# A change to a kernel

A Trainium2 kernel in raw Bass. Each change is traced through the code before it is run; then its result is given, and at the end why.

## The inputs

The reference program's inputs, by name, type and shape:

~~~text
x: float32 [12500, 64]
src: int32 [400000]
dst: int32 [400000]
edge_attr_32: float32 [400000, 32]
L0_gnn_W1: float32 [96, 64]
L0_gnn_b1: float32 [64]
L0_gnn_g1: float32 [64]
L0_gnn_be1: float32 [64]
L0_gnn_W2: float32 [64, 64]
L0_gnn_b2: float32 [64]
L0_gnn_Wu: float32 [128, 64]
L0_gnn_bu: float32 [64]
L0_gnn_gn: float32 [64]
L0_gnn_bn: float32 [64]
L1_gnn_W1: float32 [64, 256]
L1_gnn_b1: float32 [256]
L1_gnn_W2: float32 [256, 64]
L1_gnn_b2: float32 [64]
~~~

## The kernel

This version passes the check below. Parts that the changes do not touch are left out, as marked.

~~~python
import concourse.bass as bass
from concourse import mybir
from contextlib import ExitStack
def build_gnn(nc, x, src, dst, edge_t, W1, b1, g1, be1, W2, b2, Wu, bu, gn, bn, M1, c1, M2, c2, out):
    f32, i32 = mybir.dt.float32, mybir.dt.int32
    ALU = mybir.AluOpType
    ACT = mybir.ActivationFunctionType
    X = mybir.AxisListType.X
    EPS = 1e-5
    N, F = x.shape
    ED = edge_t.shape[1]
    BLOCKS, BC = src.shape[1], src.shape[2]
    EB = 128 * BC
    UN = 5
    ROUNDS = BLOCKS // UN
    WIN = 64
    WINDOWS = -(-N // WIN)
    H = M1.shape[1]
    HS = H // 128
    TP = max(t for t in range(1, 129) if N % t == 0)
    T = N // TP
    Q = 4
    CH = 20 if T % 20 == 0 else Q
    CHUNKS = T // CH
    BQ = CH // Q
    PAIRS = -(-BC // 2)
    assert BLOCKS % UN == 0 and T % CH == 0 and CH % Q == 0 and F == 64 and ED == 32 and TP * Q <= 512
    ctx = ExitStack()
    with ctx:
        def sb(name, shape, dt=f32):
            return ctx.enter_context(nc.sbuf_tensor(name, shape, dt))
        def sem(name):
            return ctx.enter_context(nc.semaphore(name))
        ptab = nc.dram_tensor("layer0_rows", (N, F), f32, kind="Internal").ap()
        htab = nc.dram_tensor("layer1_rows", (N, F), f32, kind="Internal").ap()
# ... lines 36 to 39 left out
        rel_all = sb("rel_all", [128, BLOCKS, BC])
# ... lines 41 to 58 left out
        ones = sb("ones", [1, 128])
        iot = sb("iot", [128, 128], i32)
        ident = sb("ident", [128, 128])
        wint = sb("wint", [128, BC, WIN], i32)
        winf = sb("winf", [128, BC, WIN])
        wbase = sb("wbase", [128, 1])
        xc = sb("xc", [TP, CH, F])
        sqc = sb("sqc", [TP, CH, F])
        hpad = sb("hpad", [TP, CH, 2 * F])
        stat = sb("stat", [TP, 4, CH])
        prow = sb("prow", [TP, CH, F])
        hid = sb("hid", [128, HS, Q * TP])
        cols = sb("cols", [128, 2, Q * TP])
        idx = sb("idx", [128, UN, BC], i32)
        ea = sb("ea", [ED, UN, EB])
        gat = sb("gat", [128, UN, 2 * PAIRS, F])
        oh = sb("oh", [128, UN, BC, WIN])
        sq = sb("sq", [128, 2, BC, F])
        st = sb("st", [128, 2, 2, BC])
        hT = sb("hT", [128, UN, PAIRS * 128])
        msg = sb("msg", [128, UN, BC, F])
        reln = sb("reln", [128, BC])
        zp = [ctx.enter_context(nc.psum_tensor(f"zp{i}", [128, 512], f32)) for i in range(2)]
        tp = [ctx.enter_context(nc.psum_tensor(f"tp{i}", [128, 512], f32)) for i in range(2)]
        mp = [ctx.enter_context(nc.psum_tensor(f"mp{i}", [128, 512], f32)) for i in range(2)]
        ag = [ctx.enter_context(nc.psum_tensor(f"ag{i}", [128, 512], f32)) for i in range(2)]
        x_t = x.rearrange("(t p) f -> p t f", p=TP)
        out_t = out.rearrange("(t p) f -> p t f", p=TP)
        ptab_t = ptab.rearrange("(t p) f -> p t f", p=TP)
        htab_t = htab.rearrange("(t p) f -> p t f", p=TP)
        def bcast(a, n):
            return a.unsqueeze(2).broadcast_to([a.shape[0], a.shape[1], n])
        def per_tile(a, n):
            return a.unsqueeze(1).broadcast_to([a.shape[0], n, a.shape[1]])
        NORM = 15
        def wait(eng, semaphore, value):
            if not isinstance(value, int) or value > 0:
                eng.wait_ge(semaphore, value)
        def repeated(eng, count, body):
            body(0)
            with eng.Fori(1, count) as g:
                body(g)
        turns = {}
        def wait_alone(eng, name):
            if name not in turns:
                turns[name] = sem(f"turns_of_{name}")
            eng.sem_inc(turns[name], 1)
        RSTD = 12
        def rstd(v, total, y, t, step, base):
            yi, ti = y.bitcast(i32), t.bitcast(i32)
            v.tensor_scalar(total, total, 1.0 / F, EPS, ALU.mult, ALU.add).then_inc(step, 1)
            v.wait_ge(step, base + 1)
            v.tensor_scalar(ti, total.bitcast(i32), 1, None, ALU.logical_shift_right).then_inc(step, 1)
            v.wait_ge(step, base + 2)
            v.tensor_scalar(yi, ti, -1.0, float(0x5F3759DF), ALU.mult, ALU.add).then_inc(step, 1)
            for k in range(3):
                v.wait_ge(step, base + 3 + 3 * k)
                v.scalar_tensor_tensor(t, y, -0.5, y, ALU.mult, ALU.mult).then_inc(step, 1)
                v.wait_ge(step, base + 4 + 3 * k)
                v.tensor_tensor(t, t, total, ALU.mult).then_inc(step, 1)
                v.wait_ge(step, base + 5 + 3 * k)
                v.scalar_tensor_tensor(y, t, 1.5, y, ALU.add, ALU.mult).then_inc(step, 1)
            v.wait_ge(step, base + 12)
        s_w = sem("weights_loaded")
        s_i = sem("edges_loaded")
        s_x = sem("x_loaded")
        s_iota = sem("iota_ready")
        s_const = sem("constants_ready")
        s_dstep = sem("setup_vector_steps")
        s_bp = sem("bases_broadcast")
        s_wt = sem("worst_transposed")
        s_cen = sem("centred")
# ... lines 131 to 140 left out
        WL = 16 * 19
        with nc.Block() as block:
            @block.sync
            def _(sp):
                sp.dma_start(xs[:, :, :], x_t).then_inc(s_x, 16)
                sp.dma_start(dst_all[:, :, :], dst).then_inc(s_i, 16)
                sp.dma_start(src_all[:, :, :], src).then_inc(s_i, 16)
                sp.dma_start(w1n[F:2 * F, :], W1[0:F, :]).then_inc(s_w, 16)
                sp.dma_start(w1e[:, :], W1[F:F + ED, :]).then_inc(s_w, 16)
                sp.dma_start(b1r[:, :], b1.unsqueeze(0)).then_inc(s_w, 16)
                sp.dma_start(wu[:, :], Wu).then_inc(s_w, 16)
                sp.dma_start(m1[:, :], M1).then_inc(s_w, 16)
                sp.dma_start(m2[:, :, :], M2.rearrange("(h p) f -> p h f", p=128)).then_inc(s_w, 16)
                for h in range(HS):
                    sp.dma_start(c1col[:, h:h + 1], c1[h * 128:(h + 1) * 128].unsqueeze(1)).then_inc(s_w, 16)
                for k in range(2):
                    sp.dma_start(gcol[k * F:(k + 1) * F, 0:1], g1.unsqueeze(1)).then_inc(s_w, 16)
                    sp.dma_start(gcol[k * F:(k + 1) * F, 1:2], be1.unsqueeze(1)).then_inc(s_w, 16)
                for k, row in enumerate((b2, bu, gn, bn, c2)):
                    sp.dma_start(rows[:, k, :], row.unsqueeze(0)).then_inc(s_w, 16)
                sp.wait_ge(s_const, 1)
                for k in range(2):
                    sp.dma_start(w2d[k * F:(k + 1) * F, k * F:(k + 1) * F], W2).then_inc(s_w, 16)
                def chunk(g):
                    wait(sp, s_prc, BQ * g + BQ)
                    sp.dma_start(ptab_t[:, bass.ds(g * CH, CH), :], prow[:, :, :]).then_inc(s_ps, 16)
                repeated(sp, CHUNKS, chunk)
                sp.wait_ge(s_ps, 16 * CHUNKS)
                sp.wait_ge(s_i, 32)
            @block.gpsimd
            def _(pool):
                pool.iota(iot[:, :], [[1, 128]], base=0, channel_multiplier=-1).then_inc(s_iota, 1)
                pool.iota(wint[:, :, :], [[0, BC], [1, WIN]], base=0, channel_multiplier=0).then_inc(s_iota, 1)
                def chunk(g):
                    for q in range(BQ):
                        wait(pool, s_cp, BQ * g + q + 1)
                        pool.tensor_copy(cT[:, bass.ds(g * (CH * TP) + q * Q * TP, Q * TP)],
                                         cols[:, q % 2, :]).then_inc(s_cT, 1)
                repeated(pool, CHUNKS, chunk)
            @block.vector
            def _(v):
                v.memset(w2d[:, :], 0.0).then_inc(s_const, 1)
                v.memset(ones[:, :], 1.0).then_inc(s_const, 1)
                v.memset(hpad[:, :, 0:F], 0.0).then_inc(s_const, 1)
                v.memset(gat[:, :, :, :], 0.0).then_inc(s_const, 1)
                v.memset(cT[:, N:N + WIN + 64], 0.0).then_inc(s_const, 1)
                v.wait_ge(s_iota, 2)
                v.tensor_scalar(ident[:, :], iot[:, :], 0.0, None, ALU.is_equal).then_inc(s_const, 1)
                v.tensor_copy(winf[:, :, :], wint[:, :, :]).then_inc(s_const, 1)
                v.wait_ge(s_w, WL)
                for k, w in enumerate((w1n[F:2 * F, :], w1e[:, :], b1r[:, :])):
                    p = w.shape[0]
                    lo = F if k == 0 else 0
                    m = wmean[lo:lo + p, k:k + 1]
                    v.tensor_reduce(m, w, X, ALU.add).then_inc(s_dstep, 1)
                    v.wait_ge(s_dstep, 3 * k + 1)
                    v.tensor_scalar(m, m, 1.0 / F, None, ALU.mult).then_inc(s_dstep, 1)
                    v.wait_ge(s_dstep, 3 * k + 2)
                    v.tensor_scalar(w, w, m, None, ALU.subtract).then_inc(s_dstep, 1)
                for c in range(BC):
                    v.tensor_copy(b2rep[:, c, :], rows[:, 0, :]).then_inc(s_const, 1)
                v.wait_ge(s_x, 16)
                def chunk(g):
                    xg = xs[:, bass.ds(g * CH, CH), :]
                    v.tensor_reduce(stat[:, 0, :], xg, X, ALU.add).then_inc(s_norm, 1)
                    wait(v, s_norm, NORM * g + 1)
                    v.tensor_scalar(stat[:, 1, :], stat[:, 0, :], 1.0 / F, None, ALU.mult).then_inc(s_norm, 1)
                    wait(v, s_norm, NORM * g + 2)
                    wait(v, s_pad, g)
                    v.tensor_tensor(xc[:, :, :], xg, bcast(stat[:, 1, :], F), ALU.subtract).then_inc(s_cen, 1)
                    wait(v, s_sqd, g + 1)
                    v.tensor_reduce(stat[:, 2, :], sqc[:, :, :], X, ALU.add).then_inc(s_norm, 1)
                    wait(v, s_norm, NORM * g + 3)
                    rstd(v, stat[:, 2, :], stat[:, 3, :], stat[:, 0, :], s_norm, NORM * g + 3)
                    wait(v, s_cen, 2 * g + 1)
                    v.tensor_tensor(xc[:, :, :], xc[:, :, :], bcast(stat[:, 3, :], F), ALU.mult).then_inc(s_cen, 1)
                repeated(v, CHUNKS, chunk)
                v.wait_ge(s_i, 32)
                v.tensor_copy(base_int[:, :], dst_all[0:1, :, 0]).then_inc(s_dstep, 1)
                v.tensor_copy(base_row[:, :], dst_all[0:1, :, 0]).then_inc(s_dstep, 1)
                for k in range(0, BLOCKS, 512):
                    n = min(512, BLOCKS - k)
                    v.wait_ge(s_bp, k // 512 + 1)
                    v.tensor_tensor(rel_all[:, k:k + n, :], dst_all[:, k:k + n, :],
                                    bcast(ag[k // 512][:, 0:n], BC), ALU.subtract).then_inc(s_dstep, 1)
                nb = 11 + -(-BLOCKS // 512)
                v.wait_ge(s_dstep, nb)
# ... lines 228 to 230 left out
                v.wait_ge(s_dstep, nb + 2)
                v.tensor_scalar(worst[:, 0:1], worst[:, 0:1], float(WIN - 1), None, ALU.subtract).then_inc(s_dstep, 1)
                v.tensor_scalar(worst[:, 1:2], worst[:, 1:2], -1.0, None, ALU.mult).then_inc(s_dstep, 1)
                v.wait_ge(s_dstep, nb + 4)
                v.tensor_tensor(worst[:, 2:3], worst[:, 0:1], worst[:, 1:2], ALU.max).then_inc(s_dstep, 1)
                v.wait_ge(s_wt, 1)
                v.tensor_reduce(worst_row[:, :], zp[0][0:1, 0:128], X, ALU.max).then_inc(s_dstep, 1)
                v.wait_ge(s_dstep, nb + 6)
                v.tensor_scalar(flag[:, :], worst_row[:, :], 0.0, None, ALU.is_gt).then_inc(s_dstep, 1)
                v.wait_ge(s_bp, 1 + -(-BLOCKS // 512))
                v.tensor_copy(gb[:, :, :], zp[1][:, 0:2 * F].rearrange("p (k f) -> p k f", k=2)).then_inc(s_dstep, 1)
            @block.scalar
            def _(a):
                a.wait_ge(s_const, 7)
                def chunk(g):
                    wait(a, s_cen, 2 * g + 1)
                    a.activation(sqc[:, :, :], xc[:, :, :], ACT.Square).then_inc(s_sqd, 1)
                    wait(a, s_cen, 2 * g + 2)
                    wait(a, s_padfree, g + 1)
                    a.activation(hpad[:, :, F:2 * F], xc[:, :, :], ACT.Relu).then_inc(s_pad, 1)
                    for q in range(BQ):
                        wait(a, s_tr, BQ * g + q + 1)
                        wait(a, s_cT, BQ * g + max(q - 1, 0))
                        a.activation(cols[:, q % 2, :], tp[q % 2][:, 0:Q * TP], ACT.Copy).then_inc(s_cp, 1)
                        wait(a, s_pr, BQ * g + q + 1)
                        if q == 0:
                            wait(a, s_ps, 16 * g)
                        a.activation(prow[:, q * Q:(q + 1) * Q, :],
                                     mp[q % 2][0:TP, 0:Q * F].rearrange("p (t f) -> p t f", t=Q),
                                     ACT.Copy).then_inc(s_prc, 1)
                repeated(a, CHUNKS, chunk)
            @block.tensor
            def _(pe):
                pe.sem_inc(s_padfree, 1)
                pe.wait_ge(s_const, 7)
                pe.wait_ge(s_dstep, 9)
                def chunk(g):
# ... lines 268 to 290 left out
                pe.wait_ge(s_dstep, 11 + -(-BLOCKS // 512) + 5)
                pe.transpose(zp[0][0:1, 0:128], worst[:, 2:3], ident[:, :]).then_inc(s_wt, 1)
        def gather(pool, table, n, j, done):
            for c in range(BC):
                pool.indirect_dma_start(
                    out=gat[:, j, c, :], out_offset=None, in_=table[:, :],
                    in_offset=bass.IndirectOffsetOnAxis(ap=idx[:, j, c:c + 1], axis=0)).then_inc(done, 16)
        def edge_products(pe, j):
            for c in range(BC):
                mm = pe.matmul(zp[j % 2][:, c * F:(c + 1) * F], ea[:, j, c * 128:(c + 1) * 128], w1e[:, :],
                               start=True, stop=True)
            return mm
        def transposes(pe, j):
            for k in range(PAIRS):
                mm = pe.transpose(tp[j % 2][:, k * 128:(k + 1) * 128],
                                  gat[:, j, 2 * k:2 * k + 2, :].rearrange("p c f -> p (c f)"), ident[:, :])
            return mm
        def second_products(pe, j):
            o = mp[j % 2]
            pe.matmul(o[:, 0:BC * F], ones[:, :], b2rep[:, :, :].rearrange("o c f -> o (c f)"),
                      start=True, stop=False, skip_group_check=True)
            for k in range(BC // 2):
                mm = pe.matmul(o[:, k * 128:(k + 1) * 128], hT[:, j, k * 128:(k + 1) * 128], w2d[:, :],
                               start=False, stop=(k == PAIRS - 1), skip_group_check=True)
            if BC % 2:
                k = BC // 2
                mm = pe.matmul(o[:, k * 128:k * 128 + F], hT[0:F, j, k * 128:(k + 1) * 128],
                               w2d[0:F, 0:F], start=False, stop=True, skip_group_check=True)
            return mm
        def window_sums(pe, j, rows_of):
            for c in range(BC):
                mm = pe.matmul(ag[j % 2][0:F, 0:WIN], rows_of[:, c, :], oh[:, j, c, :],
                               start=(c == 0), stop=(c == BC - 1))
            return mm
        def one_hot(v, j, rel):
            return v.tensor_tensor(oh[:, j, :, :], winf[:, :, :], bcast(rel, WIN), ALU.is_equal)
        def block_of(t, n):
            return t[:, n, :] if isinstance(n, int) else t[:, bass.ds(n, 1), :].rearrange("p o c -> p (o c)")
        def edge_of(n):
            return edge_t[n, :, :] if isinstance(n, int) else edge_t[bass.ds(n, 1), :, :].rearrange("o k e -> (o k) e")
        def indices(a, n, j):
            return a.activation(idx[:, j, :], block_of(src_all, n), ACT.Copy)
        def add_sums(v, n, j):
            b = v.value_load(base_int[0:1, bass.ds(n, 1)], min_val=0, max_val=N)
            to = cT[0:F, bass.ds(b, WIN)]
            return v.tensor_tensor(to, to, ag[j % 2][0:F, 0:WIN], ALU.add)
        def before(j):
            return 1 if j == 0 else 2
        def lagged(r, j, lag):
            r2, j2 = r + (j - lag) // UN, (j - lag) % UN
            return r2, j2, r2 * UN + j2
        def there(n):
            return not isinstance(n, int) or 0 <= n < BLOCKS
        def rounds(eng, step, lag, lead=1):
            for j in range(lead * UN):
                step(j // UN, j % UN)
            with eng.Fori(lead, ROUNDS - 1) as r:
                for j in range(UN):
                    step(r, j)
            for j in range(UN + lag):
                step(ROUNDS - 1, j)
        def flagged(eng):
            return eng.value_load(flag[0:1, 0:1], min_val=0, max_val=1)
        g_idx = sem("l0_index_ready")
        g_ea = [sem(f"l0_edges_loaded{j}") for j in range(UN)]
        g_gat = [sem(f"l0_rows_gathered{j}") for j in range(UN)]
        g_ep = sem("l0_edge_products")
        g_z = sem("l0_z_ready")
        g_sq = sem("l0_z_squared")
        g_red = sem("l0_squares_summed")
        g_rs = sem("l0_rstd_ready")
        g_n = sem("l0_z_normalised")
        g_t = sem("l0_z_transposed")
        g_h = sem("l0_hidden_ready")
        g_m = sem("l0_second_products")
        g_msg = sem("l0_messages_ready")
        g_oh = sem("l0_one_hot_ready")
        g_sum = sem("l0_window_summed")
        g_add = sem("l0_sums_added")
        with nc.Block() as block:
            @block.sync
            def _(sp):
                def step(r, j):
                    n = r * UN + j
                    wait(sp, g_ep, n - UN + 1)
                    sp.dma_start(ea[:, j, :], edge_of(n)).then_inc(g_ea[j], 16)
                with sp.If(flagged(sp) == 0):
                    rounds(sp, step, 0)
            @block.gpsimd
            def _(pool):
                def step(r, j):
                    n = r * UN + j
                    wait(pool, g_idx, n + 1)
                    wait(pool, g_t, n - UN + 1)
                    wait_alone(pool, "gpsimd")
                    gather(pool, ptab, n, j, g_gat[j])
                with pool.If(flagged(pool) == 0):
                    rounds(pool, step, 0)
            @block.tensor
            def _(pe):
                def step(r, j):
                    _, s, n = lagged(r, j, 1)
                    if there(n):
                        wait(pe, g_n, n + 1)
                        wait(pe, g_h, n + 1 - before(s))
                        transposes(pe, s).then_inc(g_t, 1)
                    _, s, n = lagged(r, j, 2)
                    if there(n):
                        wait(pe, g_h, n + 1)
                        wait(pe, g_msg, n + 1 - before(s))
                        second_products(pe, s).then_inc(g_m, 1)
                    q, s, n = lagged(r, j, -1)
                    if there(n):
                        wait(pe, g_ea[s], q * 16 + 16)
                        wait(pe, g_z, n + 1 - before(s))
                        edge_products(pe, s).then_inc(g_ep, 1)
                    _, s, n = lagged(r, j, 3)
                    if there(n):
                        wait(pe, g_msg, n + 1)
                        wait(pe, g_oh, n + 1)
                        wait(pe, g_add, n + 1 - before(s))
                        window_sums(pe, s, msg[:, s, :, :]).then_inc(g_sum, 1)
                with pe.If(flagged(pe) == 0):
                    pe.wait_ge(g_ea[0], 16)
                    edge_products(pe, 0).then_inc(g_ep, 1)
                    rounds(pe, step, 3)
            @block.scalar
            def _(a):
                def step(r, j):
                    _, s, n = lagged(r, j, 0)
                    if there(n):
                        wait(a, g_z, n + 1)
                        wait(a, g_red, n + 1 - before(s))
                        a.activation(sq[:, s % 2, :, :], gat[:, s, 0:BC, :], ACT.Square).then_inc(g_sq, 1)
                        if there(n + UN):
                            indices(a, n + UN, s).then_inc(g_idx, 1)
                    _, s, n = lagged(r, j, 1)
                    if there(n):
                        wait(a, g_t, n + 1)
                        wait(a, g_m, n + 1 - UN)
                        a.activation(hT[:, s, :], tp[s % 2][:, 0:PAIRS * 128], ACT.Silu,
                                     bias=gcol[:, 1:2], scale=gcol[:, 0:1]).then_inc(g_h, 1)
                    _, s, n = lagged(r, j, 2)
                    if there(n):
                        wait(a, g_m, n + 1)
                        wait(a, g_sum, n + 1 - UN)
                        a.activation(msg[:, s, :, :], mp[s % 2][:, 0:BC * F].rearrange("p (c f) -> p c f", c=BC),
                                     ACT.Silu).then_inc(g_msg, 1)
                with a.If(flagged(a) == 0):
                    for j in range(UN):
                        indices(a, j, j).then_inc(g_idx, 1)
                    rounds(a, step, 2, lead=2)
            @block.vector
            def _(v):
                def step(r, j):
                    q, s, n = lagged(r, j, 0)
                    z = gat[:, s, 0:BC, :]
                    if there(n):
                        wait(v, g_ep, n + 1)
                        wait(v, g_gat[s], q * (16 * BC) + 16 * BC)
                        v.tensor_tensor(z, zp[s % 2][:, 0:BC * F].rearrange("p (c f) -> p c f", c=BC), z,
                                        ALU.add).then_inc(g_z, 1)
                        wait(v, g_sum, n + 1 - UN)
                        one_hot(v, s, block_of(rel_all, n)).then_inc(g_oh, 1)
                    _, t, m = lagged(r, j, 4)
                    if there(m):
                        wait(v, g_sum, m + 1)
                        wait(v, g_add, m)
                        add_sums(v, m, t).then_inc(g_add, 1)
                    if there(n):
                        wait(v, g_sq, n + 1)
                        v.tensor_reduce(st[:, 0, 0, :], sq[:, s % 2, :, :], X, ALU.add).then_inc(g_red, 1)
                        wait(v, g_red, n + 1)
                        rstd(v, st[:, 0, 0, :], st[:, 1, 0, :], st[:, 0, 1, :], g_rs, n * RSTD)
                        v.tensor_tensor(z, z, bcast(st[:, 1, 0, :], F), ALU.mult).then_inc(g_n, 1)
                with v.If(flagged(v) == 0):
                    rounds(v, step, 4)
        def general(layer, table):
            def gsem(name):
                return sem(f"general{layer}_{name}")
            x_done, x_idx, x_ea, x_gat, x_ep = map(gsem, ("block_done", "index_ready", "edges_loaded", "rows_gathered", "edge_products"))
            x_z, x_sq, x_st, x_n, x_t = map(gsem, ("z_ready", "squared", "rstd_steps", "normalised", "transposed"))
            x_h, x_m, x_msg, x_rel, x_oh = map(gsem, ("hidden_ready", "second_products", "messages_ready", "window_steps", "one_hot_ready"))
            x_sum, x_add = map(gsem, ("window_summed", "sums_added"))
            def sync(sp):
                if layer == 0:
                    with sp.Fori(0, BLOCKS) as n:
                        sp.wait_ge(x_done, n + 1)
                        sp.dma_start(ea[:, 0, :], edge_of(n)).then_inc(x_ea, 16)
            def gpsimd(pool):
                with pool.Fori(0, BLOCKS) as n:
                    pool.wait_ge(x_idx, n + 1)
                    wait_alone(pool, "gpsimd")
                    gather(pool, table, n, 0, x_gat)
            def scalar(a):
                with a.Fori(0, BLOCKS) as n:
                    a.wait_ge(x_done, n + 1)
                    indices(a, n, 0).then_inc(x_idx, 1)
                    if layer == 0:
                        a.wait_ge(x_z, n + 1)
                        a.activation(sq[:, 0, :, :], gat[:, 0, 0:BC, :], ACT.Square).then_inc(x_sq, 1)
                        a.wait_ge(x_t, n + 1)
                        a.activation(hT[:, 0, :], tp[0][:, 0:PAIRS * 128], ACT.Silu,
                                     bias=gcol[:, 1:2], scale=gcol[:, 0:1]).then_inc(x_h, 1)
                        a.wait_ge(x_m, n + 1)
                        a.activation(msg[:, 0, :, :], mp[0][:, 0:BC * F].rearrange("p (c f) -> p c f", c=BC),
                                     ACT.Silu).then_inc(x_msg, 1)
            def tensor(pe):
                with pe.Fori(0, BLOCKS) as n:
                    if layer == 0:
                        pe.wait_ge(x_ea, 16 * n + 16)
                        pe.wait_ge(x_done, n + 1)
                        edge_products(pe, 0).then_inc(x_ep, 1)
                        pe.wait_ge(x_n, n + 1)
                        transposes(pe, 0).then_inc(x_t, 1)
                        pe.wait_ge(x_h, n + 1)
                        second_products(pe, 0).then_inc(x_m, 1)
                        pe.wait_ge(x_msg, n + 1)
                    else:
                        pe.wait_ge(x_gat, n * (16 * BC) + 16 * BC)
                    wait_alone(pe, "tensor")
                    with pe.Fori(0, WINDOWS) as w:
                        k = n * WINDOWS + w
                        pe.wait_ge(x_oh, k + 1)
                        pe.wait_ge(x_add, k + 1)
                        window_sums(pe, 0, msg[:, 0, :, :] if layer == 0 else gat[:, 0, 0:BC, :]).then_inc(x_sum, 1)
            def vector(v):
                v.sem_inc(x_done, 1)
                v.sem_inc(x_sum, 1)
                v.sem_inc(x_add, 1)
                with v.Fori(0, BLOCKS) as n:
                    v.memset(wbase[:, :], 0.0).then_inc(x_rel, 1)
                    if layer == 0:
                        v.wait_ge(x_ep, n + 1)
                        v.wait_ge(x_gat, n * (16 * BC) + 16 * BC)
                        z = gat[:, 0, 0:BC, :]
                        v.tensor_tensor(z, zp[0][:, 0:BC * F].rearrange("p (c f) -> p c f", c=BC), z,
                                        ALU.add).then_inc(x_z, 1)
                        v.wait_ge(x_sq, n + 1)
                        v.tensor_reduce(st[:, 0, 0, :], sq[:, 0, :, :], X, ALU.add).then_inc(x_st, 1)
                        v.wait_ge(x_st, n * (RSTD + 1) + 1)
                        rstd(v, st[:, 0, 0, :], st[:, 1, 0, :], st[:, 0, 1, :], x_st, n * (RSTD + 1) + 1)
                        v.tensor_tensor(z, z, bcast(st[:, 1, 0, :], F), ALU.mult).then_inc(x_n, 1)
                    with v.Fori(0, WINDOWS) as w:
                        k = n * WINDOWS + w
                        v.wait_ge(x_rel, k * 2 + n + 1)
                        v.tensor_scalar(reln[:, :], block_of(dst_all, n), wbase[:, :], None, ALU.subtract).then_inc(x_rel, 1)
                        v.wait_ge(x_rel, k * 2 + n + 2)
                        v.wait_ge(x_sum, k + 1)
                        one_hot(v, 0, reln[:, :]).then_inc(x_oh, 1)
                        v.tensor_scalar(wbase[:, :], wbase[:, :], float(WIN), None, ALU.add).then_inc(x_rel, 1)
                        v.wait_ge(x_sum, k + 2)
                        v.wait_ge(x_add, k + 1)
                        to = cT[0:F, bass.ds(w * WIN, WIN)]
                        v.tensor_tensor(to, to, ag[0][0:F, 0:WIN], ALU.add).then_inc(x_add, 1)
                    v.wait_ge(x_add, n * WINDOWS + WINDOWS + 1)
                    v.wait_ge(x_oh, n * WINDOWS + WINDOWS)
                    v.sem_inc(x_done, 1)
            with nc.Block() as block:
                @block.sync
                def _(sp):
                    with sp.If(flagged(sp) != 0):
                        sync(sp)
                @block.gpsimd
                def _(pool):
                    with pool.If(flagged(pool) != 0):
                        gpsimd(pool)
                @block.tensor
                def _(pe):
                    with pe.If(flagged(pe) != 0):
                        tensor(pe)
                @block.scalar
                def _(a):
                    with a.If(flagged(a) != 0):
                        scalar(a)
                @block.vector
                def _(v):
                    with v.If(flagged(v) != 0):
                        vector(v)
# ... lines 570 to 580 left out
        with nc.Block() as block:
            @block.gpsimd
            def _(pool):
                def chunk(g):
                    for q in range(BQ):
                        wait(pool, u_u, BQ * g + max(q - 1, 0))
                        pool.tensor_copy(cols[:, q % 2, :],
                                         cT[:, bass.ds(g * (CH * TP) + q * Q * TP, Q * TP)]).then_inc(u_w, 1)
                repeated(pool, CHUNKS, chunk)
            @block.tensor
            def _(pe):
                def chunk(g):
                    for q in range(BQ):
                        wait(pe, u_w, BQ * g + q + 1)
                        wait(pe, u_s, BQ * g + max(q - 1, 0))
                        for t in range(Q):
                            o = mp[q % 2][0:TP, t * F:(t + 1) * F]
                            pe.matmul(o, ones[:, 0:TP], rows[:, 1, :], start=True, stop=False)
                            mm = pe.matmul(o, cols[:, q % 2, t * TP:(t + 1) * TP], wu[:, :],
                                           start=False, stop=True)
                        mm.then_inc(u_u, 1)
                    wait(pe, u_h, g + 1)
                    for q in range(BQ):
                        wait(pe, u_cp, BQ * g + max(q - 1, 0))
                        wait_alone(pe, "tensor")
                        for t in range(Q):
                            mm = pe.transpose(tp[q % 2][0:F, t * TP:(t + 1) * TP], prow[:, q * Q + t, :],
                                              ident[0:TP, 0:TP])
                        mm.then_inc(u_t, 1)
                repeated(pe, CHUNKS, chunk)
            @block.scalar
            def _(a):
                def chunk(g):
                    for q in range(BQ):
                        wait(a, u_u, BQ * g + q + 1)
                        wait(a, u_v, g * (2 * NORM + 2))
                        a.activation(xc[:, q * Q:(q + 1) * Q, :],
                                     mp[q % 2][0:TP, 0:Q * F].rearrange("p (t f) -> p t f", t=Q),
                                     ACT.Silu).then_inc(u_s, 1)
                    for k in range(2):
                        wait(a, u_c, 2 * g + k + 1)
                        a.activation(sqc[:, :, :], xc[:, :, :], ACT.Square).then_inc(u_q, 1)
                    wait(a, u_v, g * (2 * NORM + 2) + 2 * NORM + 2)
                    wait(a, u_st, 16 * g)
                    wait(a, u_t, BQ * g)
                    a.activation(prow[:, :, :], xc[:, :, :], ACT.Relu).then_inc(u_h, 1)
                    for q in range(BQ):
                        wait(a, u_t, BQ * g + q + 1)
                        a.activation(cT[0:F, bass.ds(g * (CH * TP) + q * Q * TP, Q * TP)],
                                     tp[q % 2][0:F, 0:Q * TP], ACT.Copy).then_inc(u_cp, 1)
                repeated(a, CHUNKS, chunk)
            @block.vector
            def _(v):
                def norm(base, g, k):
                    v.tensor_reduce(stat[:, 0, :], xc[:, :, :], X, ALU.add).then_inc(u_v, 1)
                    v.wait_ge(u_v, base + 1)
                    v.tensor_scalar(stat[:, 1, :], stat[:, 0, :], 1.0 / F, None, ALU.mult).then_inc(u_v, 1)
                    v.wait_ge(u_v, base + 2)
                    v.tensor_tensor(xc[:, :, :], xc[:, :, :], bcast(stat[:, 1, :], F), ALU.subtract).then_inc(u_c, 1)
                    v.wait_ge(u_q, 2 * g + k + 1)
                    v.tensor_reduce(stat[:, 2, :], sqc[:, :, :], X, ALU.add).then_inc(u_v, 1)
                    v.wait_ge(u_v, base + 3)
                    rstd(v, stat[:, 2, :], stat[:, 3, :], stat[:, 0, :], u_v, base + 3)
                    v.wait_ge(u_c, 2 * g + k + 1)
                    v.tensor_tensor(xc[:, :, :], xc[:, :, :], bcast(stat[:, 3, :], F), ALU.mult).then_inc(u_v, 1)
                u_x = sem("residual_steps")
                def chunk(g):
                    wait(v, u_s, BQ * g + BQ)
                    norm(g * (2 * NORM + 2), g, 0)
                    wait(v, u_v, g * (2 * NORM + 2) + NORM + 1)
                    v.tensor_tensor(xc[:, :, :], xc[:, :, :], per_tile(gb[0:TP, 0, :], CH), ALU.mult).then_inc(u_x, 1)
                    wait(v, u_x, 4 * g + 1)
                    v.tensor_tensor(xc[:, :, :], xc[:, :, :], per_tile(gb[0:TP, 1, :], CH), ALU.add).then_inc(u_x, 1)
                    wait(v, u_x, 4 * g + 2)
                    xg = xs[:, bass.ds(g * CH, CH), :]
                    v.tensor_tensor(xc[:, :, :], xg, xc[:, :, :], ALU.add).then_inc(u_x, 1)
                    wait(v, u_x, 4 * g + 3)
                    v.tensor_scalar(xg, xc[:, :, :], 1.0, None, ALU.mult).then_inc(u_x, 1)
                    wait(v, u_x, 4 * g + 4)
                    norm(g * (2 * NORM + 2) + NORM + 1, g, 1)
                    wait(v, u_h, g + 1)
                repeated(v, CHUNKS, chunk)
            @block.sync
            def _(sp):
                def chunk(g):
                    wait(sp, u_h, g + 1)
                    sp.dma_start(htab_t[:, bass.ds(g * CH, CH), :], prow[:, :, :]).then_inc(u_st, 16)
                repeated(sp, CHUNKS, chunk)
                sp.wait_ge(u_st, 16 * CHUNKS)
# ... lines 670 to 672 left out
        k_sum = sem("l1_window_summed")
        k_add = sem("l1_sums_added")
        with nc.Block() as block:
            @block.gpsimd
            def _(pool):
                def step(r, j):
                    n = r * UN + j
                    wait(pool, k_idx, n + 1)
                    wait(pool, k_sum, n - UN + 1)
                    wait_alone(pool, "gpsimd")
                    gather(pool, htab, n, j, k_gat[j])
                with pool.If(flagged(pool) == 0):
                    rounds(pool, step, 0)
            @block.scalar
            def _(a):
                def step(r, j):
                    n = r * UN + j
                    wait(a, k_sum, n - UN + 1)
                    indices(a, n, j).then_inc(k_idx, 1)
                with a.If(flagged(a) == 0):
                    rounds(a, step, 0)
            @block.tensor
            def _(pe):
                def step(r, j):
                    n = r * UN + j
                    wait(pe, k_gat[j], r * (16 * BC) + 16 * BC)
                    wait(pe, k_oh, n + 1)
                    wait(pe, k_add, n + 1 - before(j))
                    window_sums(pe, j, gat[:, j, 0:BC, :]).then_inc(k_sum, 1)
                with pe.If(flagged(pe) == 0):
                    rounds(pe, step, 0)
            @block.vector
            def _(v):
                def step(r, j):
                    _, s, m = lagged(r, j, -1)
                    if there(m):
                        wait(v, k_sum, m + 1 - UN)
                        one_hot(v, s, block_of(rel_all, m)).then_inc(k_oh, 1)
                    n = r * UN + j
                    wait(v, k_sum, n + 1)
                    wait(v, k_add, n)
                    add_sums(v, n, j).then_inc(k_add, 1)
                with v.If(flagged(v) == 0):
                    one_hot(v, 0, block_of(rel_all, 0)).then_inc(k_oh, 1)
                    rounds(v, step, 0)
        general(1, htab)
# ... lines 719 to 723 left out
        BATCHES = T // Q
        with nc.Block() as block:
            @block.tensor
            def _(pe):
                def batch(b):
                    wait(pe, e_r, HS * b)
                    for h in range(HS):
                        pe.matmul(tp[h][:, 0:Q * TP], m1[:, h * 128:(h + 1) * 128],
                                  cT[0:F, bass.ds(b * (Q * TP), Q * TP)], start=True, stop=True).then_inc(e_h, 1)
                    wait(pe, e_r, HS * b + HS)
                    wait(pe, e_x, b)
                    for t in range(Q):
                        o = mp[0][0:TP, t * F:(t + 1) * F]
                        pe.matmul(o, ones[:, 0:TP], rows[:, 4, :], start=True, stop=False)
                        for h in range(HS):
                            mm = pe.matmul(o, hid[:, h, t * TP:(t + 1) * TP], m2[:, h, :],
                                           start=False, stop=(h == HS - 1))
                    mm.then_inc(e_o, 1)
                repeated(pe, BATCHES, batch)
            @block.scalar
            def _(a):
                def batch(b):
                    for h in range(HS):
                        wait(a, e_h, HS * b + h + 1)
                        wait(a, e_o, b)
                        a.activation(hid[:, h, :], tp[h][:, 0:Q * TP], ACT.Relu, bias=c1col[:, h:h + 1]).then_inc(e_r, 1)
                repeated(a, BATCHES, batch)
            @block.vector
            def _(v):
                def batch(b):
                    wait(v, e_o, b + 1)
                    xb = xs[:, bass.ds(b * Q, Q), :]
                    v.tensor_tensor(xb, xb, mp[0][0:TP, 0:Q * F].rearrange("p (t f) -> p t f", t=Q),
                                    ALU.add).then_inc(e_x, 1)
                repeated(v, BATCHES, batch)
            @block.sync
            def _(sp):
                def batch(b):
                    wait(sp, e_x, b + 1)
                    sp.dma_start(out_t[:, bass.ds(b * Q, Q), :], xs[:, bass.ds(b * Q, Q), :]).then_inc(e_st, 16)
                repeated(sp, BATCHES, batch)
                sp.wait_ge(e_st, 16 * BATCHES)
BLOCK_COLUMNS = 5
INPUTS = ["x", "src", "dst", "edge_t", "L0_gnn_W1", "L0_gnn_b1", "L0_gnn_g1", "L0_gnn_be1", "L0_gnn_W2", "L0_gnn_b2",
          "L0_gnn_Wu", "L0_gnn_bu", "L0_gnn_gn", "L0_gnn_bn", "L1_gnn_W1", "L1_gnn_b1", "L1_gnn_W2", "L1_gnn_b2"]
def kernel(x, src, dst, edge_attr_32, **weights):
# ... lines 770 to 772 left out
    E, ED = edge_attr_32.shape
# ... lines 774 to 784 left out
    args = [nc.dram_tensor(f"in_{n}", arrays[n].shape, mybir.dt.from_np(arrays[n].dtype), kind="ExternalInput").ap()
            for n in INPUTS]
    out = nc.dram_tensor("out", arrays["x"].shape, mybir.dt.float32, kind="ExternalOutput").ap()
# ... lines 788 to 791 left out
~~~

## The check

Each version is built for the chip and then run in the instruction-level simulator with its race detector on. The run must end, and the outputs must be finite and agree with the reference within bounds. A version can fail by a data race, a semaphore race, a deadlock, NaN or inf, wrong values, a read of memory that it has not written, or a refusal by the build. The simulator fills memory that was never written with NaN and refuses most reads of bytes that still belong to an earlier tile.

## Change 1, to the kernel above

~~~diff
--- before.py
+++ after.py
@@ -71,10 +71,11 @@
         cols = sb("cols", [128, 2, Q * TP])
         idx = sb("idx", [128, UN, BC], i32)
         ea = sb("ea", [ED, UN, EB])
-        gat = sb("gat", [128, UN, 2 * PAIRS, F])
+        gat = sb("gat", [128, UN, BC, F])
+        zn = sb("zn", [128, 2, 2 * PAIRS, F])
         oh = sb("oh", [128, UN, BC, WIN])
         sq = sb("sq", [128, 2, BC, F])
-        st = sb("st", [128, 2, 2, BC])
+        st = sb("st", [128, UN, 3, BC])
         hT = sb("hT", [128, UN, PAIRS * 128])
         msg = sb("msg", [128, UN, BC, F])
         reln = sb("reln", [128, BC])
@@ -103,22 +104,26 @@
             if name not in turns:
                 turns[name] = sem(f"turns_of_{name}")
             eng.sem_inc(turns[name], 1)
+        HALF = 6
         RSTD = 12
+        def rstd_step(v, k, total, y, t):
+            if k == 0:
+                return v.tensor_scalar(total, total, 1.0 / F, EPS, ALU.mult, ALU.add)
+            if k == 1:
+                return v.tensor_scalar(t.bitcast(i32), total.bitcast(i32), 1, None, ALU.logical_shift_right)
+            if k == 2:
+                return v.tensor_scalar(y.bitcast(i32), t.bitcast(i32), -1.0, float(0x5F3759DF), ALU.mult, ALU.add)
+            if k % 3 == 0:
+                return v.scalar_tensor_tensor(t, y, -0.5, y, ALU.mult, ALU.mult)
+            if k % 3 == 1:
+                return v.tensor_tensor(t, t, total, ALU.mult)
+            return v.scalar_tensor_tensor(y, t, 1.5, y, ALU.add, ALU.mult)
         def rstd(v, total, y, t, step, base):
-            yi, ti = y.bitcast(i32), t.bitcast(i32)
-            v.tensor_scalar(total, total, 1.0 / F, EPS, ALU.mult, ALU.add).then_inc(step, 1)
-            v.wait_ge(step, base + 1)
-            v.tensor_scalar(ti, total.bitcast(i32), 1, None, ALU.logical_shift_right).then_inc(step, 1)
-            v.wait_ge(step, base + 2)
-            v.tensor_scalar(yi, ti, -1.0, float(0x5F3759DF), ALU.mult, ALU.add).then_inc(step, 1)
-            for k in range(3):
-                v.wait_ge(step, base + 3 + 3 * k)
-                v.scalar_tensor_tensor(t, y, -0.5, y, ALU.mult, ALU.mult).then_inc(step, 1)
-                v.wait_ge(step, base + 4 + 3 * k)
-                v.tensor_tensor(t, t, total, ALU.mult).then_inc(step, 1)
-                v.wait_ge(step, base + 5 + 3 * k)
-                v.scalar_tensor_tensor(y, t, 1.5, y, ALU.add, ALU.mult).then_inc(step, 1)
-            v.wait_ge(step, base + 12)
+            for k in range(RSTD):
+                if k:
+                    v.wait_ge(step, base + k)
+                rstd_step(v, k, total, y, t).then_inc(step, 1)
+            v.wait_ge(step, base + RSTD)
         s_w = sem("weights_loaded")
         s_i = sem("edges_loaded")
         s_x = sem("x_loaded")
@@ -182,7 +187,7 @@
                 v.memset(w2d[:, :], 0.0).then_inc(s_const, 1)
                 v.memset(ones[:, :], 1.0).then_inc(s_const, 1)
                 v.memset(hpad[:, :, 0:F], 0.0).then_inc(s_const, 1)
-                v.memset(gat[:, :, :, :], 0.0).then_inc(s_const, 1)
+                v.memset(zn[:, :, :, :], 0.0).then_inc(s_const, 1)
                 v.memset(cT[:, N:N + WIN + 64], 0.0).then_inc(s_const, 1)
                 v.wait_ge(s_iota, 2)
                 v.tensor_scalar(ident[:, :], iot[:, :], 0.0, None, ALU.is_equal).then_inc(s_const, 1)
@@ -303,7 +308,7 @@
         def transposes(pe, j):
             for k in range(PAIRS):
                 mm = pe.transpose(tp[j % 2][:, k * 128:(k + 1) * 128],
-                                  gat[:, j, 2 * k:2 * k + 2, :].rearrange("p c f -> p (c f)"), ident[:, :])
+                                  zn[:, j % 2, 2 * k:2 * k + 2, :].rearrange("p c f -> p (c f)"), ident[:, :])
             return mm
         def second_products(pe, j):
             o = mp[j % 2]
@@ -358,7 +363,8 @@
         g_z = sem("l0_z_ready")
         g_sq = sem("l0_z_squared")
         g_red = sem("l0_squares_summed")
-        g_rs = sem("l0_rstd_ready")
+        g_ra = sem("l0_rstd_first_steps")
+        g_rb = sem("l0_rstd_last_steps")
         g_n = sem("l0_z_normalised")
         g_t = sem("l0_z_transposed")
         g_h = sem("l0_hidden_ready")
@@ -381,7 +387,7 @@
                 def step(r, j):
                     n = r * UN + j
                     wait(pool, g_idx, n + 1)
-                    wait(pool, g_t, n - UN + 1)
+                    wait(pool, g_n, n - UN + 1)
                     wait_alone(pool, "gpsimd")
                     gather(pool, ptab, n, j, g_gat[j])
                 with pool.If(flagged(pool) == 0):
@@ -389,12 +395,12 @@
             @block.tensor
             def _(pe):
                 def step(r, j):
-                    _, s, n = lagged(r, j, 1)
+                    _, s, n = lagged(r, j, 3)
                     if there(n):
                         wait(pe, g_n, n + 1)
                         wait(pe, g_h, n + 1 - before(s))
                         transposes(pe, s).then_inc(g_t, 1)
-                    _, s, n = lagged(r, j, 2)
+                    _, s, n = lagged(r, j, 4)
                     if there(n):
                         wait(pe, g_h, n + 1)
                         wait(pe, g_msg, n + 1 - before(s))
@@ -404,7 +410,7 @@
                         wait(pe, g_ea[s], q * 16 + 16)
                         wait(pe, g_z, n + 1 - before(s))
                         edge_products(pe, s).then_inc(g_ep, 1)
-                    _, s, n = lagged(r, j, 3)
+                    _, s, n = lagged(r, j, 5)
                     if there(n):
                         wait(pe, g_msg, n + 1)
                         wait(pe, g_oh, n + 1)
@@ -413,7 +419,7 @@
                 with pe.If(flagged(pe) == 0):
                     pe.wait_ge(g_ea[0], 16)
                     edge_products(pe, 0).then_inc(g_ep, 1)
-                    rounds(pe, step, 3)
+                    rounds(pe, step, 5, lead=2)
             @block.scalar
             def _(a):
                 def step(r, j):
@@ -421,16 +427,16 @@
                     if there(n):
                         wait(a, g_z, n + 1)
                         wait(a, g_red, n + 1 - before(s))
-                        a.activation(sq[:, s % 2, :, :], gat[:, s, 0:BC, :], ACT.Square).then_inc(g_sq, 1)
+                        a.activation(sq[:, s % 2, :, :], gat[:, s, :, :], ACT.Square).then_inc(g_sq, 1)
                         if there(n + UN):
                             indices(a, n + UN, s).then_inc(g_idx, 1)
-                    _, s, n = lagged(r, j, 1)
+                    _, s, n = lagged(r, j, 3)
                     if there(n):
                         wait(a, g_t, n + 1)
                         wait(a, g_m, n + 1 - UN)
                         a.activation(hT[:, s, :], tp[s % 2][:, 0:PAIRS * 128], ACT.Silu,
                                      bias=gcol[:, 1:2], scale=gcol[:, 0:1]).then_inc(g_h, 1)
-                    _, s, n = lagged(r, j, 2)
+                    _, s, n = lagged(r, j, 4)
                     if there(n):
                         wait(a, g_m, n + 1)
                         wait(a, g_sum, n + 1 - UN)
@@ -439,32 +445,55 @@
                 with a.If(flagged(a) == 0):
                     for j in range(UN):
                         indices(a, j, j).then_inc(g_idx, 1)
-                    rounds(a, step, 2, lead=2)
+                    rounds(a, step, 4, lead=2)
             @block.vector
             def _(v):
+                def first_step(k, s, n):
+                    if there(n):
+                        wait(v, g_ra if k else g_red, n * HALF + k if k else n + 1)
+                        rstd_step(v, k, st[:, s, 0, :], st[:, s, 1, :], st[:, s, 2, :]).then_inc(g_ra, 1)
+                def last_step(k, s, n):
+                    if there(n):
+                        wait(v, g_rb if k else g_ra, n * HALF + (k if k else HALF))
+                        rstd_step(v, HALF + k, st[:, s, 0, :], st[:, s, 1, :], st[:, s, 2, :]).then_inc(g_rb, 1)
                 def step(r, j):
                     q, s, n = lagged(r, j, 0)
-                    z = gat[:, s, 0:BC, :]
+                    _, s1, n1 = lagged(r, j, 1)
+                    _, s2, n2 = lagged(r, j, 2)
+                    _, s6, n6 = lagged(r, j, 6)
+                    last_step(0, s2, n2)
+                    first_step(0, s1, n1)
                     if there(n):
                         wait(v, g_ep, n + 1)
                         wait(v, g_gat[s], q * (16 * BC) + 16 * BC)
-                        v.tensor_tensor(z, zp[s % 2][:, 0:BC * F].rearrange("p (c f) -> p c f", c=BC), z,
-                                        ALU.add).then_inc(g_z, 1)
+                        v.tensor_tensor(gat[:, s, :, :], zp[s % 2][:, 0:BC * F].rearrange("p (c f) -> p c f", c=BC),
+                                        gat[:, s, :, :], ALU.add).then_inc(g_z, 1)
+                    last_step(1, s2, n2)
+                    first_step(1, s1, n1)
+                    if there(n):
                         wait(v, g_sum, n + 1 - UN)
                         one_hot(v, s, block_of(rel_all, n)).then_inc(g_oh, 1)
-                    _, t, m = lagged(r, j, 4)
-                    if there(m):
-                        wait(v, g_sum, m + 1)
-                        wait(v, g_add, m)
-                        add_sums(v, m, t).then_inc(g_add, 1)
+                    last_step(2, s2, n2)
+                    first_step(2, s1, n1)
+                    if there(n6):
+                        wait(v, g_sum, n6 + 1)
+                        wait(v, g_add, n6)
+                        add_sums(v, n6, s6).then_inc(g_add, 1)
+                    last_step(3, s2, n2)
+                    first_step(3, s1, n1)
                     if there(n):
                         wait(v, g_sq, n + 1)
-                        v.tensor_reduce(st[:, 0, 0, :], sq[:, s % 2, :, :], X, ALU.add).then_inc(g_red, 1)
-                        wait(v, g_red, n + 1)
-                        rstd(v, st[:, 0, 0, :], st[:, 1, 0, :], st[:, 0, 1, :], g_rs, n * RSTD)
-                        v.tensor_tensor(z, z, bcast(st[:, 1, 0, :], F), ALU.mult).then_inc(g_n, 1)
+                        v.tensor_reduce(st[:, s, 0, :], sq[:, s % 2, :, :], X, ALU.add).then_inc(g_red, 1)
+                    for k in range(4, HALF):
+                        last_step(k, s2, n2)
+                        first_step(k, s1, n1)
+                    if there(n2):
+                        wait(v, g_rb, n2 * HALF + HALF)
+                        wait(v, g_t, n2 - 1)
+                        v.tensor_tensor(zn[:, s2 % 2, 0:BC, :], gat[:, s2, :, :], bcast(st[:, s2, 1, :], F),
+                                        ALU.mult).then_inc(g_n, 1)
                 with v.If(flagged(v) == 0):
-                    rounds(v, step, 4)
+                    rounds(v, step, 6, lead=2)
         def general(layer, table):
             def gsem(name):
                 return sem(f"general{layer}_{name}")
@@ -488,7 +517,7 @@
                     indices(a, n, 0).then_inc(x_idx, 1)
                     if layer == 0:
                         a.wait_ge(x_z, n + 1)
-                        a.activation(sq[:, 0, :, :], gat[:, 0, 0:BC, :], ACT.Square).then_inc(x_sq, 1)
+                        a.activation(sq[:, 0, :, :], gat[:, 0, :, :], ACT.Square).then_inc(x_sq, 1)
                         a.wait_ge(x_t, n + 1)
                         a.activation(hT[:, 0, :], tp[0][:, 0:PAIRS * 128], ACT.Silu,
                                      bias=gcol[:, 1:2], scale=gcol[:, 0:1]).then_inc(x_h, 1)
@@ -513,7 +542,7 @@
                         k = n * WINDOWS + w
                         pe.wait_ge(x_oh, k + 1)
                         pe.wait_ge(x_add, k + 1)
-                        window_sums(pe, 0, msg[:, 0, :, :] if layer == 0 else gat[:, 0, 0:BC, :]).then_inc(x_sum, 1)
+                        window_sums(pe, 0, msg[:, 0, :, :] if layer == 0 else gat[:, 0, :, :]).then_inc(x_sum, 1)
             def vector(v):
                 v.sem_inc(x_done, 1)
                 v.sem_inc(x_sum, 1)
@@ -523,14 +552,14 @@
                     if layer == 0:
                         v.wait_ge(x_ep, n + 1)
                         v.wait_ge(x_gat, n * (16 * BC) + 16 * BC)
-                        z = gat[:, 0, 0:BC, :]
+                        z = gat[:, 0, :, :]
                         v.tensor_tensor(z, zp[0][:, 0:BC * F].rearrange("p (c f) -> p c f", c=BC), z,
                                         ALU.add).then_inc(x_z, 1)
                         v.wait_ge(x_sq, n + 1)
                         v.tensor_reduce(st[:, 0, 0, :], sq[:, 0, :, :], X, ALU.add).then_inc(x_st, 1)
                         v.wait_ge(x_st, n * (RSTD + 1) + 1)
-                        rstd(v, st[:, 0, 0, :], st[:, 1, 0, :], st[:, 0, 1, :], x_st, n * (RSTD + 1) + 1)
-                        v.tensor_tensor(z, z, bcast(st[:, 1, 0, :], F), ALU.mult).then_inc(x_n, 1)
+                        rstd(v, st[:, 0, 0, :], st[:, 0, 1, :], st[:, 0, 2, :], x_st, n * (RSTD + 1) + 1)
+                        v.tensor_tensor(zn[:, 0, 0:BC, :], z, bcast(st[:, 0, 1, :], F), ALU.mult).then_inc(x_n, 1)
                     with v.Fori(0, WINDOWS) as w:
                         k = n * WINDOWS + w
                         v.wait_ge(x_rel, k * 2 + n + 1)
@@ -698,7 +727,7 @@
                     wait(pe, k_gat[j], r * (16 * BC) + 16 * BC)
                     wait(pe, k_oh, n + 1)
                     wait(pe, k_add, n + 1 - before(j))
-                    window_sums(pe, j, gat[:, j, 0:BC, :]).then_inc(k_sum, 1)
+                    window_sums(pe, j, gat[:, j, :, :]).then_inc(k_sum, 1)
                 with pe.If(flagged(pe) == 0):
                     rounds(pe, step, 0)
             @block.vector
~~~

### Trace

1. Hunks in order.
- Buffers: `gat` loses its pad column group (now `[128, UN, BC, F]`). New `zn [128, 2, 2 * PAIRS, F]`. `st` becomes `[128, UN, 3, BC]`.
- `rstd` is split into `rstd_step`, with `HALF = 6`.
- The setup memset moves from `gat` to `zn`.
- `transposes` reads `zn[:, j % 2]`.
- `g_rs` is replaced by `g_ra` and `g_rb`.
- The gather waits on `g_n` instead of `g_t`.
- PE lags go 1, 2, 3 to 3, 4, 5, with `lead=2`.
- ScalarE lags go 1, 2 to 3, 4.
- The VectorE step interleaves four blocks. The add into `cT` moves from lag 4 to lag 6, and the multiply writes `zn` at lag 2.
- `general` and the layer 1 pass use the new shapes.

2. Space and operands. With `BLOCK_COLUMNS = 5`, PAIRS is 3. Per partition `gat` goes from 7680 to 6400 bytes, `zn` adds 3072 and `st` goes from 80 to 300, so growth is about 2 KiB. The total cannot be formed because some allocations are left out. The new operands are VectorE, ScalarE and TensorE views in SBUF, or one PSUM input beside an SBUF one, all starting at partition 0. These are ordinary.

3. Does the transpose read an unwritten pad? `transposes` takes columns `2 * k:2 * k + 2`, so column 5 of `zn` is read. `v.memset(zn[:, :, :, :], 0.0)` writes it, and the multiply writes only `0:BC`. The memset still counts as one `s_const` increment, so `wait_ge(s_const, 7)` keeps its count. The pad closes.

4. `rstd_step` arithmetic. k = 0, 1, 2 are scale, shift and seed. k = 3..11 repeat the three iteration operations, since 3, 6, 9 give `k % 3 == 0`. `first_step` does 0..5 and `last_step` does 6..11. `first_step(k)` waits for `g_ra >= n*6 + k`, and `last_step(0)` waits for `g_ra >= n*6 + 6`. Only VectorE increments either, one block per step in order, so block 2 spans 13..18. Each dependent pair has a wait on its predecessor. The multiply waits for `g_rb >= n2*6 + 6`. The order matches the old routine.

5. Is `gat` overwritten early? The gather for block n waits for `g_n >= n - 4`, which means the multiply of n-5 has finished. That multiply is the last reader of the slot: the square came before it through `g_sq` and the reduce, and the transposes now read `zn`. `idx` for n+5 is written after `g_z` of n, by which time block n's gather has completed. Closed.

6. Does the `zn` write overtake the transpose? Slot parities run 0,1,0,1,0,0,1, so blocks 4 and 5 share `zn[:, 0]`. The wait is `wait(v, g_t, n2 - 1)`. For block 5 it asks for 4, which covers blocks 0..3 and not block 4. The other reuse waits use `before(s)`, which would ask for 5.
- Block 5 is multiplied in VectorE step 7. Earlier in that step comes `wait(v, g_sum, n + 1 - UN)` with n = 7, so `g_sum >= 3`, the window sums of block 2.
- PE emits those at lag 5, in PE step 7, after that step's lag-3 `transposes` of block 4.
- The Trainium skill's TensorE page says MATMULs start and complete in program order, and a transpose is a MATMUL in transpose mode. So block 4's read has finished.
- In the tail with n >= BLOCKS, the remaining n2 are in slots 3 and 4, never slot 0.
The short wait is covered by the one-hot's wait.

7. That cover means VectorE step i needs PE step i's last operation before it can continue. Is there a cycle? The waits of VectorE step i, in order, are:
- `g_ep >= i+1`, which is emitted in PE step i-1;
- the one-hot's `g_sum >= i-4`, which is window block i-5 in PE step i;
- the add of block i-6, which comes only after the one-hot.

PE step i's window block i-5 waits for `g_msg >= i-4`, `g_oh >= i-4` and `g_add >= i-4 - before(s)`.
- With s nonzero, `g_add >= i-6` covers blocks up to i-7, added in VectorE step i-1. No cycle.
- With s = 0, `before` is 1 and `g_add >= i-5` covers blocks up to i-6. Block i-6 is added in VectorE step i, after the one-hot.

8. First trips by hand.
- i = 5: window block 0 has slot 0 and a bound of 0+1-1 = 0, so the helper skips the wait. The one-hot of block 5 asks for `g_sum >= 1`, which PE step 5 supplies.
- i = 9: window block 4 asks for `g_add >= 4+1-2 = 3`, so blocks 0..2. Block 2 is added in VectorE step 8. The one-hot of block 9 asks for 5 and gets it.
- After VectorE step 9 the adds cover blocks 0..3, so `g_add` is 4.
- i = 10: the one-hot of block 10 asks for `g_sum >= 10 + 1 - 5 = 6`, so window block 5 must be done. Block 5 has slot 0 and asks for `g_add >= 5 + 1 - 1 = 5`, so block 4 must be added. `n6` = 10 - 6 = 4, and that add stands after `one_hot(v, s, ...)` in VectorE step 10.

VectorE stands at `g_sum >= 6` and PE at `g_add >= 5`. Neither count can move.

9. Could another increment free it? `g_sum` is raised only by `window_sums(...).then_inc(g_sum, 1)` in this PE stream, and `g_add` only by `add_sums(...).then_inc(g_add, 1)` in this VectorE stream. Both wait in program order. In the earlier version the add was at lag 4, so block 4 was added in step 8 and the bound of 5 was met before step 10. The change to lag 6 moved it behind the wait.

10. Is step 10 reached? The path needs `flag == 0` and BLOCKS > 10. With `lead=2`, steps 0..9 are unrolled and step 10 is the first trip of the `Fori`. The code's loop over `range(0, BLOCKS, 512)` suggests many blocks. The flagged path runs `general`, whose waits are unchanged and whose new views agree.

11. Anything earlier? PE step i uses `g_n >= i-2` from VectorE step i-1, and `g_h >= i-3` from ScalarE step i-1. ScalarE's `hT` at lag 3 uses PE step i's transposes. Edge products of i+1 need at most `g_z >= i+1`, and that add stands before the one-hot. `sq` reuse waits on `g_red` with `before`. Nothing stops sooner.

12. Weighing. The `zn` wait looks short but is ordered by `g_sum`. The cycle between the one-hot of block 10, the window sums of block 5 and the add of block 4 holds on every schedule once the fast path reaches block 10. The forecast is a hang.

Verdict before the run: it deadlocks (chance of passing: 4 in 100).

### Result

The version deadlocked.

~~~text
DeadlockException: Deadlock detected!
simulate(): machine quiescent with 25 timeline(s) still parked — deadlock:
  Core 0: DVE waits for PE, PE waits for DVE.
  The program has branches, so an instruction said to be still to come may never run.
  Core 0: DVE is stuck at I-5442 (FusedRegOps, just before kernel.py:331): l0_window_summed (Sem142) is 5 and must be >= 6. PE I-1259 (Matmult, kernel.py:327) would add 1, but comes 4 instructions after I-1255, where PE is stuck; 14 more instructions would add to it.
  Core 0: PE is stuck at I-1255 (Matmult, kernel.py:327): l0_sums_added (Sem143) is 4 and must be >= 5. DVE I-2320 (TensorTensor, kernel.py:341) would add 1, but comes 13 instructions after I-5442, where DVE is stuck; 15 more instructions would add to it.
  Core 0: PL is stuck at I-891 (EventSemaphore, just before kernel.py:300): l0_z_normalised (Sem136) is 8 and must be >= 9. DVE I-2355 (TensorTensor, kernel.py:493) would add 1, but comes 28 inst
~~~

## Trying a fix

Steps 7 and 8 found it: DVE waits for `l0_window_summed` 6 (holds 5), PE for `l0_sums_added` 5 (holds 4). The repair must put the lag-6 add before `one_hot`. Swapping them keeps every lag and buffer bound. The `PL` line is cut; its wait follows DVE's stop.

~~~diff
--- before.py
+++ after.py
@@ -471,13 +471,13 @@
                     last_step(1, s2, n2)
                     first_step(1, s1, n1)
-                    if there(n):
-                        wait(v, g_sum, n + 1 - UN)
-                        one_hot(v, s, block_of(rel_all, n)).then_inc(g_oh, 1)
-                    last_step(2, s2, n2)
-                    first_step(2, s1, n1)
                     if there(n6):
                         wait(v, g_sum, n6 + 1)
                         wait(v, g_add, n6)
                         add_sums(v, n6, s6).then_inc(g_add, 1)
+                    last_step(2, s2, n2)
+                    first_step(2, s1, n1)
+                    if there(n):
+                        wait(v, g_sum, n + 1 - UN)
+                        one_hot(v, s, block_of(rel_all, n)).then_inc(g_oh, 1)
                     last_step(3, s2, n2)
                     first_step(3, s1, n1)
~~~

In step 10 the add of block 4 needs `g_sum >= 5`, supplied by PE step 9. It raises `g_add` to 5, PE sums block 5, and the one-hot of block 10 passes. No count or space changes. The one-hot still precedes the multiply, so the short `g_t` wait before the `zn` write keeps its cover. The remaining risk is a race or wrong value after step 10, which the hang hid; none was found in the reuse waits. Chance of passing: 91 in 100.

The patched version passed the check.

The run confirms that the swap ends the cycle and that no fault lay hidden behind it under this check; it was not run on a chip. The patch cures the fault and keeps the change whole. It gives up issuing the one-hot before the lag-6 add. "The repair must put the lag-6 add before `one_hot`" is too strong: by the same count, an add at lag 5 is another way (not run). The bound in `wait(v, g_t, n2 - 1)` could become `n2 + 1 - before(s2)`, so that the `zn` write no longer leans on the one-hot's wait; that alone would not end the cycle.

## Why change 1 failed

The deciding rule comes from the code: each stream waits in program order, and `g_sum` and `g_add` each have one incrementing stream. Before the change, lag 4 put the add of block n-4 in VectorE step n, so a one-hot never stood ahead of an add it needed. The Trainium skill's hang-debugging page lists unsatisfiable semaphore waits as a cause of hangs, so a chip on this path would hang too (not run).

The trace in hindsight. The forecast was right, and step 8 decided it. Step 6 overstates with "The other reuse waits use `before(s)`": `hT`, `msg` and `oh` wait on `n + 1 - UN`. Step 7 says "The waits of VectorE step i, in order, are" and lists three; it omits `g_gat[s]`, `g_sq`, `g_t` and the rstd waits, without effect on the cycle. Step 4's wait for `first_step(k)` holds only for k above 0: `first_step(0)` waits for `g_red >= n + 1`, which leaves its conclusion standing. Step 10 rested on a guess that BLOCKS exceeds 10 and the flag is 0; the result settles both. Step 6's cover for `zn` recounts correctly, and the patched version passed with that short wait unchanged. The `general` path is not settled by these results.

To carry over. When a software pipeline's lags are lengthened, recount every slot-reuse wait at the slot where `before` is strictest, and check that the increment it needs does not stand behind a wait that only the waiting instruction, or one after it in its stream, can satisfy.
